# Expert weight and token tiles fetched by register-addressed block DMAs on the sync queue, with new pacing rules for the GpSimd gathers and scatters

A Trainium2 kernel in Tile, reviewed for correctness before it was run.

## The reference

~~~python
import numpy as np
import jax
import jax.numpy as jnp
def _softmax(x, axis=-1):
    return jax.nn.softmax(x, axis=axis)
def _gelu(x):
    return jax.nn.gelu(x, approximate=True)
def _silu(x):
    return jax.nn.silu(x)
def _sigmoid(x):
    return jax.nn.sigmoid(x)
def _layernorm(x, axis=-1, eps=1e-05):
    m = jnp.mean(x, axis=axis, keepdims=True)
    v = jnp.var(x, axis=axis, keepdims=True)
    return (x - m) / jnp.sqrt(v + eps)
def _scatter_add(tgt, idx, src, axis=0):
    return tgt.at[idx].add(src)
def _segment_sum(src, seg, n):
    return jax.ops.segment_sum(src, seg, n)
kernel_name = 'mk_seq_postln_d1_jaxref_r8_889007'
def setup_inputs(seed: int=0):
    np.random.seed(seed)
    _w = jnp.asarray
    def _L0_attn_setup():
        import jax, jax.numpy as jnp
        import numpy as np
        D_MODEL = 128
        N_HEADS = 16
        LAMBDA = 0.5
        EPS = 1e-09
        key = jax.random.key(seed)
        ks = jax.random.split(key, 5)
        B, L, D = (2, 256, D_MODEL)
        scale = 1.0 / np.sqrt(D)
        return {'x': jax.random.normal(ks[0], (B, L, D), dtype=jnp.float32), 'Wq': jax.random.normal(ks[1], (D, D), dtype=jnp.float32) * scale, 'bq': jnp.zeros((D,), dtype=jnp.float32), 'Wk': jax.random.normal(ks[2], (D, D), dtype=jnp.float32) * scale, 'bk': jnp.zeros((D,), dtype=jnp.float32), 'Wv': jax.random.normal(ks[3], (D, D), dtype=jnp.float32) * scale, 'bv': jnp.zeros((D,), dtype=jnp.float32), 'Wo': jax.random.normal(ks[4], (D, D), dtype=jnp.float32) * scale, 'bo': jnp.zeros((D,), dtype=jnp.float32)}
    _L0_attn_in = _L0_attn_setup()
    def _L0_ffn_setup():
        import jax, jax.numpy as jnp
        import numpy as np
        JITTER_EPS = 0.01
        def phi_routing(logits, jitter_eps=JITTER_EPS):
            m, sel = jax.lax.top_k(logits, 2)
            T, E = logits.shape
            m1 = m[:, :1]
            factor1 = jnp.maximum(jnp.abs(logits), m1)
            mask1 = (m1 - logits) / factor1 > 2.0 * jitter_eps
            p1 = jax.nn.softmax(jnp.where(mask1, -jnp.inf, logits), axis=-1)
            mult1 = jnp.take_along_axis(p1, sel[:, :1], axis=-1)
            m2 = m[:, 1:2]
            factor2 = jnp.maximum(jnp.abs(logits), m2)
            mask2 = (m2 - logits) / factor2 > 2.0 * jitter_eps
            drop_top1 = jnp.arange(E)[None, :] == sel[:, :1]
            p2 = jax.nn.softmax(jnp.where(mask2 | drop_top1, -jnp.inf, logits), axis=-1)
            mult2 = jnp.take_along_axis(p2, sel[:, 1:2], axis=-1)
            return (jnp.concatenate([mult1, mult2], axis=-1), sel)
        key = jax.random.key(seed)
        k = jax.random.split(key, 5)
        B, S, H, F, E = (1, 64, 128, 512, 8)
        return {'hidden_states': jax.random.normal(k[0], (B, S, H), jnp.float32), 'gate_w': jax.random.normal(k[1], (E, H), jnp.float32) * 0.02, 'w1': jax.random.normal(k[2], (E, F, H), jnp.float32) * 0.02, 'w2': jax.random.normal(k[3], (E, H, F), jnp.float32) * 0.02, 'w3': jax.random.normal(k[4], (E, F, H), jnp.float32) * 0.02}
    _L0_ffn_in = _L0_ffn_setup()
    _d = {'L0_attn_x': _L0_attn_in['x'], 'L0_attn_Wq': _L0_attn_in['Wq'], 'L0_attn_bq': _L0_attn_in['bq'], 'L0_attn_Wk': _L0_attn_in['Wk'], 'L0_attn_bk': _L0_attn_in['bk'], 'L0_attn_Wv': _L0_attn_in['Wv'], 'L0_attn_bv': _L0_attn_in['bv'], 'L0_attn_Wo': _L0_attn_in['Wo'], 'L0_attn_bo': _L0_attn_in['bo'], 'L0_ffn_gate_w': _L0_ffn_in['gate_w'], 'L0_ffn_w1': _L0_ffn_in['w1'], 'L0_ffn_w2': _L0_ffn_in['w2'], 'L0_ffn_w3': _L0_ffn_in['w3']}
    _x0 = _d['L0_attn_x']
    _d['L0_attn_x'] = jax.random.normal(jax.random.fold_in(jax.random.key(seed), 1), (16, 512, 128), dtype=_x0.dtype)
    del _x0
    return _d
def reference(L0_attn_x, L0_attn_Wq, L0_attn_bq, L0_attn_Wk, L0_attn_bk, L0_attn_Wv, L0_attn_bv, L0_attn_Wo, L0_attn_bo, L0_ffn_gate_w, L0_ffn_w1, L0_ffn_w2, L0_ffn_w3):
    def _L0_attn_ref(x, Wq, bq, Wk, bk, Wv, bv, Wo, bo):
        import jax, jax.numpy as jnp
        import numpy as np
        D_MODEL = 128
        N_HEADS = 16
        LAMBDA = 0.5
        EPS = 1e-09
        B, L, D = x.shape
        H = N_HEADS
        dk = D // H
        def heads(y):
            return y.reshape(B, L, H, dk).transpose(0, 2, 1, 3)
        Q = heads(x @ Wq.T + bq)
        K = heads(x @ Wk.T + bk)
        V = heads(x @ Wv.T + bv)
        scores = jnp.einsum('bhqd,bhkd->bhqk', Q, K) / jnp.sqrt(jnp.float32(dk))
        probs = jax.nn.softmax(scores, axis=-1)
        intervened = probs.at[:, :, :, 0].set(0.0)
        denom = jnp.clip(intervened.sum(axis=-1, keepdims=True), 1e-09, None)
        intervened = intervened / denom
        combined = probs + LAMBDA * (intervened - probs)
        attn_out = jnp.einsum('bhqk,bhkd->bhqd', combined, V)
        attn_out = attn_out.transpose(0, 2, 1, 3).reshape(B, L, D)
        return attn_out @ Wo.T + bo
    def _L0_ffn_ref(hidden_states, gate_w, w1, w2, w3):
        import jax, jax.numpy as jnp
        import numpy as np
        JITTER_EPS = 0.01
        def phi_routing(logits, jitter_eps=JITTER_EPS):
            m, sel = jax.lax.top_k(logits, 2)
            T, E = logits.shape
            m1 = m[:, :1]
            factor1 = jnp.maximum(jnp.abs(logits), m1)
            mask1 = (m1 - logits) / factor1 > 2.0 * jitter_eps
            p1 = jax.nn.softmax(jnp.where(mask1, -jnp.inf, logits), axis=-1)
            mult1 = jnp.take_along_axis(p1, sel[:, :1], axis=-1)
            m2 = m[:, 1:2]
            factor2 = jnp.maximum(jnp.abs(logits), m2)
            mask2 = (m2 - logits) / factor2 > 2.0 * jitter_eps
            drop_top1 = jnp.arange(E)[None, :] == sel[:, :1]
            p2 = jax.nn.softmax(jnp.where(mask2 | drop_top1, -jnp.inf, logits), axis=-1)
            mult2 = jnp.take_along_axis(p2, sel[:, 1:2], axis=-1)
            return (jnp.concatenate([mult1, mult2], axis=-1), sel)
        B, S, H = hidden_states.shape
        E = w1.shape[0]
        x = hidden_states.reshape(-1, H)
        logits = x @ gate_w.T
        routing_weights, selected = phi_routing(logits)
        T = x.shape[0]
        wte = jnp.zeros((T, E), x.dtype).at[jnp.arange(T)[:, None], selected].add(routing_weights)
        out = jnp.zeros_like(x)
        for e in range(E):
            h = jax.nn.silu(x @ w1[e].T) * (x @ w3[e].T)
            out = out + wte[:, e:e + 1] * (h @ w2[e].T)
        return out.reshape(B, S, H)
    x = L0_attn_x
    x = _layernorm(x + _L0_attn_ref(x, L0_attn_Wq, L0_attn_bq, L0_attn_Wk, L0_attn_bk, L0_attn_Wv, L0_attn_bv, L0_attn_Wo, L0_attn_bo), axis=-1)
    x = _layernorm(x + _L0_ffn_ref(x, L0_ffn_gate_w, L0_ffn_w1, L0_ffn_w2, L0_ffn_w3), axis=-1)
    return x
_drawn_inputs = setup_inputs
def setup_inputs(seed=0):
    import zlib
    import numpy as np
    out = dict(_drawn_inputs(seed))
    spreads = {'L0_attn_bq': (0.0, 0.756),
     'L0_attn_bk': (0.0, 0.8),
     'L0_attn_bv': (0.0, 0.1),
     'L0_attn_bo': (0.0, 0.1)}
    factors = {'L0_ffn_gate_w': 3.968, 'L0_ffn_w1': 3.481, 'L0_ffn_w2': 3.463, 'L0_ffn_w3': 3.464}
    for name, (base, spread) in spreads.items():
        noise = np.random.default_rng([zlib.crc32(name.encode()), seed]).standard_normal(out[name].shape)
        drawn = base * np.exp(spread * noise) if base else spread * noise
        out[name] = jnp.asarray(drawn.astype(out[name].dtype))
    for name, factor in factors.items():
        out[name] = (out[name] * factor).astype(out[name].dtype)
    return out
~~~

## The kernel before

This version passed the check below.

~~~python
import math
from contextlib import ExitStack
import concourse.bass as bass
import concourse.tile as tile
from concourse import mybir
from concourse._compat import with_exitstack
from concourse.masks import make_identity
F32 = mybir.dt.float32
F32R = mybir.dt.float32r
BF16 = mybir.dt.bfloat16
AF = mybir.ActivationFunctionType
ALU = mybir.AluOpType
AX = mybir.AxisListType
P = 128
NHEADS = 16
DK = 8
NG = 4
HR = 32
NPC = 3
HV = 32
GROUPS = (3, 4, 4, 3, 2)
SPG = max(GROUPS)
BIG = 3.0e38
LEAD = 20
LN_EPS = 1e-5
DEN_MIN = 1e-9
JITTER2 = 0.02
@with_exitstack
def post_ln_layer(
    ctx: ExitStack,
    tc: tile.TileContext,
    x: bass.AP,
    wqT: bass.AP,
    bq: bass.AP,
    wkT: bass.AP,
    bk: bass.AP,
    wvT: bass.AP,
    bv: bass.AP,
    woT: bass.AP,
    bo: bass.AP,
    gateT: bass.AP,
    w1T: bass.AP,
    w2T: bass.AP,
    w3T: bass.AP,
    out: bass.AP,
):
    nc = tc.nc
    B, L, D = x.shape
    E, F = w1T.shape[1], w1T.shape[2]
    NT = L // P
    NFC = F // P
    SCALE = 1.0 / math.sqrt(DK)
    assert D == P and L == 512 and NT == 4
    const = ctx.enter_context(tc.tile_pool(name="const", bufs=1))
    work = ctx.enter_context(tc.tile_pool(name="work", bufs=2))
    small = ctx.enter_context(tc.tile_pool(name="small", bufs=2))
    ps = ctx.enter_context(tc.tile_pool(name="ps", bufs=1, space=bass.MemoryType.PSUM))
    group = ctx.enter_context(tc.tile_pool(name="group", bufs=3))
    dram = ctx.enter_context(tc.tile_pool(name="dram", bufs=2, space=bass.MemoryType.DRAM))
    banks = ps.tile([P, 8, 512], F32, name="banks")
    SCORES, MAXIMA, HIDDEN, ELSE, AV = 0, 2, 4, 6, 7
    freed = {k: 0 for k in range(AV)}
    held = []
    shared = [True]
    dealt = [0]
    def age(*ks):
        return min(dealt[0] - freed[k] if k in freed else -1 for k in ks)
    def take(k):
        del freed[k]
        return k
    def release(*ks):
        for k in ks:
            assert k not in freed
            freed[k] = dealt[0]
    def take_pair(home):
        if shared[0] and (home != HIDDEN or AV in freed):
            home = max((SCORES, MAXIMA, HIDDEN), key=lambda k: age(k, k + 1))
        k = home
        return take(k), take(k + 1)
    def pair(ks):
        return banks[:, ks[0] : ks[1] + 1, :]
    def one(dtype=F32):
        def worth(k):
            return age(k, k ^ 1) - 800 if k < ELSE else min(age(k), 800)
        k = max((k for k in sorted(freed) if shared[0] or k >= ELSE), key=worth)
        held.append(take(k))
        bank = banks[:, k, :]
        return bank if dtype == F32 else bank.bitcast(dtype)
    def mm(out, lhsT, rhs, start=True, stop=True):
        nc.tensor.matmul(out, lhsT, rhs, start=start, stop=stop)
        dealt[0] += 2 * rhs.shape[-1]
    class Counted:
        ISSUE = 150
        walked = 0
        def __getattr__(self, name):
            op = getattr(nc.vector, name)
            def counted(*args, **kwargs):
                wide = max(a[:].free_size() for a in args if hasattr(a, "shape"))
                self.walked += wide + self.ISSUE
                return op(*args, **kwargs)
            return counted
    dve = Counted()
    def turned(out, src, identity):
        nc.tensor.transpose(out, src, identity)
        dealt[0] += P
    ident = const.tile([P, P], F32, name="ident")
    make_identity(nc, ident)
    xts = {}
    def load_x(b):
        xt = work.tile([P, NT, D], F32, tag="xt", name=f"xt{b}", bufs=3)
        nc.sync.dma_start(xt, x[b].rearrange("(p t) d -> p t d", t=NT))
        xts[b] = xt
    load_x(0)
    dense = const.tile([P, 4, D], F32, name="dense")
    for i, w in enumerate((wqT, wkT, wvT, woT)):
        nc.sync.dma_start(dense[:, i, :], w)
    gate = const.tile([P, E], F32, name="gate")
    nc.sync.dma_start(gate, gateT)
    bvb = const.tile([P, D], F32, name="bvb")
    nc.sync.dma_start(bvb, bv.partition_broadcast(P))
    bob = const.tile([P, D], F32, name="bob")
    nc.sync.dma_start(bob, bo.partition_broadcast(P))
    bqk = const.tile([P, 2], F32, name="bqk")
    for i, bias in enumerate((bq, bk)):
        nc.sync.dma_start(bqk[:, i : i + 1], bias.rearrange("(d o) -> d o", o=1))
    NOPS = 3
    qts, kts, mts = [], [], []
    for i in range(NOPS):
        qts.append(const.tile([P, 2, L], F32R, name=f"qt{i}"))
        kts.append(const.tile([P, 2, L], F32R, name=f"kt{i}"))
        mts.append(const.tile([P, 2, L], BF16, name=f"mt{i}"))
    ones_b = const.tile([P, P], BF16, name="ones_b")
    nc.gpsimd.memset(ones_b, 1.0)
    ident_b = const.tile([P, P], BF16, name="ident_b")
    dve.tensor_copy(ident_b, ident)
    keymask = const.tile([P, 1], F32, name="keymask")
    dve.memset(keymask, 1.0)
    dve.memset(keymask[0:1, :], 0.0)
    vaugs = []
    for i in range(2):
        va = const.tile([P, NT, NHEADS, HV], F32, name=f"vaug{i}")
        nc.gpsimd.memset(va, 0.0)
        nc.gpsimd.memset(va[:, :, :, 16:18], 2.0)
        dve.tensor_scalar(
            va[:, 0, :, 17:18], va[:, 0, :, 17:18], keymask, None, ALU.mult
        )
        vaugs.append(va)
    revidx = const.tile([P, E], F32, name="revidx")
    for e in range(E):
        dve.memset(revidx[:, e : e + 1], float(E - e))
    mhalf = const.tile([P, NT], F32, name="mhalf")
    dve.memset(mhalf, -0.5)
    WROW = 2 * F + NFC * D
    wcat = dram.tile([E * P, WROW], F32, name="wcat")
    def concat_weights():
        rows = wcat.rearrange("(e p) c -> p e c", p=P)
        nc.sync.dma_start(rows[:, :, 0:F], w1T)
        nc.sync.dma_start(rows[:, :, F : 2 * F], w3T)
        nc.sync.dma_start(rows[:, :, 2 * F : WROW], w2T.rearrange("p e c d -> p e (c d)"))
    def tiles_of(cap):
        return 2 * cap // P + E - 1
    CAP = SPG * L
    JT = CAP // P
    KT = tiles_of(CAP)
    before = const.tile([P, P], F32, name="before")
    nc.gpsimd.memset(before, 1.0)
    nc.gpsimd.affine_select(
        before, before, pattern=[[1, P]], compare_op=ALU.is_gt, fill=0.0, base=0,
        channel_multiplier=-1,
    )
    zeros = const.tile([P, 512], F32, name="zeros")
    nc.gpsimd.memset(zeros, 0.0)
    ones = const.tile([P, P], F32, name="ones")
    nc.gpsimd.memset(ones, 1.0)
    ones8 = const.tile([P, E], F32, name="ones8")
    dve.memset(ones8, 1.0)
    zero8 = const.tile([P, E], F32, name="zero8")
    dve.memset(zero8, 0.0)
    edge = const.tile([P, JT], F32, name="edge")
    for j in range(JT):
        dve.memset(edge[:, j : j + 1], float(j * P))
    kidx = const.tile([P, KT], F32, name="kidx")
    for k in range(KT):
        dve.memset(kidx[:, k : k + 1], float(k))
    pidx_i = const.tile([P, 1], mybir.dt.int32, name="pidx_i")
    nc.gpsimd.iota(pidx_i, pattern=[[0, 1]], base=0, channel_multiplier=1)
    pidx = const.tile([P, 1], F32, name="pidx")
    dve.tensor_copy(pidx, pidx_i)
    def transposed(dst, src_tiles):
        for t, s in enumerate(src_tiles):
            turned(dst[:, t * P : (t + 1) * P], s, ident)
    def layernorm(dst, z, tag):
        st = small.tile([P, NT, 6], F32, tag="lnst", name=f"lnst{tag}")
        mv = small.tile([P, NT, 2], F32, tag="lnmv", name=f"lnmv{tag}")
        for t in range(NT):
            dve.bn_stats(st[:, t, :], z[:, t, :])
            if t % 2 == 1:
                yield None
        for t in range(NT):
            dve.bn_aggr(mv[:, t, :], st[:, t, :])
        rs = small.tile([P, NT], F32, tag="lnrs", name=f"lnrs{tag}")
        dve.tensor_scalar_add(rs, mv[:, :, 1], LN_EPS)
        nc.gpsimd.tensor_tensor(rs, rs, mhalf, ALU.pow)
        yield None
        yield None
        off = small.tile([P, NT], F32, tag="lnoff", name=f"lnoff{tag}")
        dve.scalar_tensor_tensor(off, mv[:, :, 0], -1.0, rs, ALU.mult, ALU.mult)
        for t in range(NT):
            nc.scalar.activation(
                dst[:, t, :], z[:, t, :], AF.Identity, bias=off[:, t : t + 1],
                scale=rs[:, t : t + 1],
            )
    ONE = "one"
    PAIR = "pair"
    TURN = "turn"
    NOW = "now"
    SCORE = 680
    qkrows, xTs, vas, xbs, nms, oTs = {}, {}, {}, {}, {}, {}
    def project(b):
        xt = xts[b]
        yield ONE
        pt = one()
        transposed(pt, [xt[:, t, :] for t in range(NT)])
        xT = work.tile([P, L], F32, tag="xT", name=f"xT{b}", bufs=3)
        nc.scalar.copy(xT, pt)
        xTs[b] = xT
        qkrows[b] = [
            dram.tile([NHEADS, HR, L], F32, tag=f"{n}row", name=f"{n}row{b}") for n in "qk"
        ]
        for i, rows in enumerate(qkrows[b]):
            yield ONE
            qk = one()
            mm(qk, dense[:, i, :], xT)
            hi = work.tile([P, L], F32R, tag=f"hi{i}", name=f"hi{i}_{b}", bufs=1)
            nc.scalar.activation(hi, qk, AF.Identity, bias=bqk[:, i : i + 1])
            lo = work.tile([P, L], F32R, tag=f"lo{i}", name=f"lo{i}_{b}", bufs=1)
            dve.scalar_tensor_tensor(
                lo, qk, bqk[:, i : i + 1], hi.bitcast(F32), ALU.add, ALU.subtract
            )
            for r, src in enumerate(((hi, lo, lo, hi), (hi, lo, hi, lo))[i]):
                nc.sync.dma_start(rows[:, DK * r : DK * r + DK, :], src.bitcast(F32))
    def values(b):
        yield ONE
        xt, xT = xts.pop(b), xTs.pop(b)
        xb = work.tile([P, NT, D], F32, tag="xb", name=f"xb{b}", bufs=3)
        nc.gpsimd.tensor_tensor(
            xb, xt, bob.unsqueeze(1).to_broadcast([P, NT, D]), ALU.add
        )
        va = vaugs[b % 2]
        pv = one()
        for t in range(NT):
            mm(pv[:, t * D : (t + 1) * D], xT[:, t * P : (t + 1) * P], dense[:, 2, :])
        dve.tensor_tensor(
            va[:, :, :, 0:DK],
            pv.rearrange("p (t h d) -> p t h d", t=NT, d=DK),
            bvb.rearrange("p (h d) -> p h d", d=DK).unsqueeze(1).to_broadcast([P, NT, NHEADS, DK]),
            ALU.add,
        )
        nc.gpsimd.tensor_copy(va[:, 1:NT, :, DK : 2 * DK], va[:, 1:NT, :, 0:DK])
        dve.tensor_scalar(
            va[:, 0, :, DK : 2 * DK], va[:, 0, :, 0:DK], keymask, None, ALU.mult
        )
        xbs[b], vas[b] = xb, va
    def operands(b, half):
        return tuple(o[(2 * b + half) % NOPS] for o in (qts, kts, mts))
    def load_operands(b, half):
        for o, rows in zip(operands(b, half), qkrows[b]):
            nc.sync.dma_start(
                o.bitcast(F32),
                rows[8 * half : 8 * half + 8, :, :].rearrange("(s j) r l -> (j r) s l", j=4),
            )
    def maxima(b, n):
        half, s, t, m = n // 16, n // 8 % 2, n // 2 % 4, 1 - n % 2
        qt, kt, _ = operands(b, half)
        if n % 16 == 0:
            nms[b, half] = small.tile([P, NT, 2, 4], F32, tag="nm", name=f"nm{b}_{half}")
        ks = take_pair(MAXIMA)
        pm = pair(ks)
        for u in range(2):
            at = slice(HR * (2 * m + u), HR * (2 * m + u + 1))
            nc.tensor.matmul(
                pm[:, u, :], qt[at, s, t * P : (t + 1) * P], kt[at, s, :], start=True, stop=True
            )
        dealt[0] += SCORE // 2
        return ks, nms[b, half][:, t, s, 2 * m : 2 * m + 2]
    def reduce_maxima(ks, nm):
        dve.tensor_reduce(nm, pair(ks), AX.X, ALU.max, negate=True)
        release(*ks)
    def put_maxima(b, half):
        yield NOW
        nm = nms.pop((b, half)).rearrange("p t s j -> p t j s")
        pc = small.tile([P, NT, 4, NPC, 2], BF16, tag="pc", name=f"pc{b}_{half}")
        for r in range(NPC):
            dve.tensor_copy(pc[:, :, :, r, :], nm)
            if r < NPC - 1:
                rest = small.tile([P, NT, 4, 2], F32, tag="rest", name=f"rest{b}_{half}_{r}")
                dve.tensor_tensor(rest, nm, pc[:, :, :, r, :], ALU.subtract)
                nm = rest
        yield ONE
        n = 8 * NPC
        pm = one(BF16)
        for t in range(NT):
            turned(
                pm[0:n, t * P : (t + 1) * P],
                pc[:, t, :, :, :].rearrange("p j r s -> p (j r s)"), ident_b,
            )
        mT = work.tile([n, L], BF16, tag="mT", name=f"mT{b}_{half}", bufs=1)
        nc.scalar.copy(mT, pm[0:n, 0:L])
        mt = operands(b, half)[2]
        for j in range(4):
            nc.sync.dma_start(
                mt[HR * j : HR * j + NPC, :, :], mT[2 * NPC * j : 2 * NPC * (j + 1), :]
            )
    exs = {}
    def scores(b, n):
        g, c, m = n // 8, n // 2 % 4, n % 2
        qt, kt, mt = operands(b, g // 2)
        ks = take_pair(SCORES)
        pc = pair(ks)
        for first in (True, False):
            for u in range(2):
                at = HR * (2 * m + u)
                if first:
                    nc.tensor.matmul(
                        pc[:, u, :], ones_b[at : at + NPC, :], mt[at : at + NPC, g % 2, :],
                        start=True, stop=False,
                    )
                else:
                    nc.tensor.matmul(
                        pc[:, u, :], kt[at : at + HR, g % 2, c * P : (c + 1) * P],
                        qt[at : at + HR, g % 2, :], start=False, stop=True,
                    )
            if first:
                yield
        dealt[0] += SCORE // 2
        yield ks
    def exponentials(b, n, ks):
        ex = work.tile([P, 2, L], F32, tag="ex", name=f"ex{b}_{n}", bufs=4)
        nc.scalar.activation(ex, pair(ks), AF.Exp, scale=SCALE)
        release(*ks)
        exs[b, n] = ex
    def weighted(b, n):
        g, c = n // 8, n // 2 % 4
        av, ex = banks[:, AV, :], (exs.pop((b, n)), exs.pop((b, n + 1)))
        for j in range(4):
            nc.tensor.matmul(
                av[32 * j : 32 * j + 32, :], vas[b][:, c, 4 * g + j, :], ex[j // 2][:, j % 2, :],
                start=(c == 0), stop=(c == NT - 1),
            )
        dealt[0] += 2 * L
        if c == NT - 1:
            oT = work.tile([P, L], F32, tag="oT", name=f"oT{b}_{g}", bufs=5)
            nc.scalar.copy(oT, av)
            oTs[b, g] = oT
    def after_attention(b, grp):
        at = work.tile([P, NT, D], F32, tag="at", name=f"at{b}", bufs=1)
        aw = work.tile([P, NT, NHEADS, 18], F32, tag="aw", name=f"aw{b}", bufs=1)
        for t in range(NT):
            yield ONE
            po = one()
            transposed(po, [oTs[b, g][:, t * P : (t + 1) * P] for g in range(NG)])
            nc.scalar.copy(aw[:, t, :, :], po.rearrange("p (h r) -> p h r", r=HV)[:, :, 0:18])
        yield None
        n = NT * NHEADS
        heads = aw.rearrange("p t h r -> p (t h) r")
        dve.scalar_tensor_tensor(
            heads[:, :, 17], heads[:, :, 16], DEN_MIN, heads[:, :, 17], ALU.mult, ALU.max
        )
        den = small.tile([P, n, 2], F32, tag="den", name=f"den{b}")
        dve.reciprocal(den, heads[:, :, 16:18])
        yield None
        both = work.tile([P, n, 2, DK], F32, tag="both", name=f"both{b}", bufs=1)
        dve.tensor_tensor(
            both,
            heads[:, :, 0:16].rearrange("p h (s d) -> p h s d", d=DK),
            den.unsqueeze(3).to_broadcast([P, n, 2, DK]),
            ALU.mult,
        )
        nc.gpsimd.tensor_tensor(
            at.rearrange("p t (h d) -> p (t h) d", d=DK), both[:, :, 0, :], both[:, :, 1, :], ALU.add
        )
        yield None
        yield ONE
        pa = one()
        transposed(pa, [at[:, t, :] for t in range(NT)])
        aT = work.tile([P, L], F32, tag="aT", name=f"aT{b}", bufs=1)
        nc.scalar.copy(aT, pa)
        yield ONE
        pa = one()
        for t in range(NT):
            mm(pa[:, t * D : (t + 1) * D], aT[:, t * P : (t + 1) * P], dense[:, 3, :])
        z = work.tile([P, NT, D], F32, tag="z", name=f"z{b}")
        dve.tensor_tensor(
            z, pa.rearrange("p (t d) -> p t d", d=D), xbs.pop(b), ALU.add
        )
        yield None
        x1 = work.tile([P, NT, D], F32, tag="x1", name=f"x1_{b}")
        yield from layernorm(x1, z, f"a{b}")
        nc.sync.dma_start(grp.x1[b - grp.first], x1.rearrange("p t d -> p (t d)"))
        yield ONE
        px = one()
        transposed(px, [x1[:, t, :] for t in range(NT)])
        x1T = work.tile([P, L], F32, tag="x1T", name=f"x1T{b}", bufs=1)
        nc.scalar.copy(x1T, px)
        yield from route(b, x1, x1T, grp)
        if b == grp.first + grp.size - 1:
            yield None
            yield from plan(grp)
            ready.append(grp)
    class Group:
        def __init__(self, g):
            self.g, self.size, self.first = g, GROUPS[g], sum(GROUPS[:g])
            self.cap = self.size * L
            self.tiles = tiles_of(self.cap)
            self.puts = f"puts{g}"
            self.xg = xgs[g % 2][0 : E * self.cap, :]
            self.yg = dram.tile([KT * P, D], F32, tag="yg", name=f"yg{g}")[0 : self.tiles * P, :]
            self.x1 = dram.tile([SPG, P, NT * D], F32, tag="x1d", name=f"x1d{g}", bufs=3)
            self.wts = group.tile([P, SPG, 2, NT], F32, tag="wts", name=f"wts{g}")
            self.rank = group.tile([P, SPG, 2, NT], F32, tag="rk", name=f"rk{g}")
            self.oh = group.tile([P, SPG, 2 * NT, E], F32, tag="oh", name=f"oh{g}")
            self.count = zero8
            self.last = False
    xgs = []
    for i in range(2):
        xgs.append(dram.tile([E * CAP, D], F32, name=f"xg{i}", bufs=1))
    CLEARS = 8
    def clear(i, part):
        rows = E * CAP // CLEARS
        wide = rows * D // P
        nc.sync.dma_start(
            xgs[i][part * rows : (part + 1) * rows, :]
            .rearrange("(p r) d -> p (r d)", p=P).rearrange("p (n c) -> p n c", c=512),
            zeros.unsqueeze(1).to_broadcast([P, wide // 512, 512]),
        )
    def route(b, x1, x1T, grp):
        i = b - grp.first
        yield ONE
        pg = one()
        for t in range(NT):
            mm(pg[:, t * E : (t + 1) * E], x1T[:, t * P : (t + 1) * P], gate)
        lg = small.tile([P, 2, NT, E], F32, tag="lg", name=f"lg{b}")
        nc.scalar.copy(lg[:, 0, :, :], pg[:, 0 : NT * E].rearrange("p (t e) -> p t e", e=E))
        mx = small.tile([P, 2, NT], F32, tag="mx", name=f"mx{b}")
        oh = grp.oh[:, i, :, :].rearrange("p (s t) e -> p s t e", s=2)
        ix = small.tile([P, 2, NT], F32, tag="ix", name=f"ix{b}")
        wide = [P, NT, E]
        for s in range(2):
            yield None
            if s == 1:
                dve.scalar_tensor_tensor(
                    lg[:, 1, :, :], oh[:, 0, :, :], -BIG, lg[:, 0, :, :], ALU.mult, ALU.add
                )
            dve.tensor_reduce(mx[:, s, :], lg[:, s, :, :], AX.X, ALU.max)
            eq = small.tile(wide, F32, tag="eq", name=f"eq{b}_{s}")
            dve.tensor_tensor(
                eq, lg[:, s, :, :], mx[:, s, :].unsqueeze(2).to_broadcast(wide), ALU.is_equal
            )
            dve.tensor_tensor(eq, eq, revidx.unsqueeze(1).to_broadcast(wide), ALU.mult)
            dve.tensor_reduce(ix[:, s, :], eq, AX.X, ALU.max)
            dve.tensor_tensor(
                oh[:, s, :, :], eq, ix[:, s, :].unsqueeze(2).to_broadcast(wide), ALU.is_equal
            )
        yield None
        ab = small.tile(wide, F32, tag="ab", name=f"ab{b}")
        dve.scalar_tensor_tensor(
            ab, lg[:, 0, :, :], -1.0, lg[:, 0, :, :], ALU.mult, ALU.max
        )
        fac = small.tile([P, 2, NT, E], F32, tag="fac", name=f"fac{b}")
        for s in range(2):
            dve.tensor_tensor(
                fac[:, s, :, :], ab, mx[:, s, :].unsqueeze(2).to_broadcast(wide), ALU.max
            )
        yield None
        dif = small.tile([P, 2 * NT, E], F32, tag="dif", name=f"dif{b}")
        dve.tensor_tensor(
            dif,
            mx.rearrange("p s t -> p (s t)").unsqueeze(2).to_broadcast([P, 2 * NT, E]),
            lg.rearrange("p s t e -> p (s t) e"),
            ALU.subtract,
        )
        keep = small.tile([P, 2 * NT, E], F32, tag="keep", name=f"keep{b}")
        dve.scalar_tensor_tensor(
            keep, fac.rearrange("p s t e -> p (s t) e"), JITTER2, dif, ALU.mult, ALU.is_ge
        )
        ez = small.tile([P, 2 * NT, E], F32, tag="ez", name=f"ez{b}")
        nc.scalar.activation(ez, dif, AF.Exp, scale=-1.0)
        yield None
        dve.tensor_tensor(ez, ez, keep, ALU.mult)
        sm = small.tile([P, 2 * NT], F32, tag="sm", name=f"sm{b}")
        dve.tensor_reduce(sm, ez, AX.X, ALU.add)
        dve.reciprocal(sm, sm)
        dve.scalar_tensor_tensor(
            ez, oh.rearrange("p s t e -> p (s t) e"), 0.5,
            sm.unsqueeze(2).to_broadcast([P, 2 * NT, E]), ALU.mult, ALU.mult,
        )
        dve.tensor_reduce(
            grp.wts[:, i, :, :], ez.rearrange("p (s t) e -> p s t e", s=2), AX.X, ALU.add
        )
        sel = small.tile(wide, F32, tag="sel", name=f"sel{b}")
        dve.tensor_tensor(sel, oh[:, 0, :, :], oh[:, 1, :, :], ALU.add)
        yield ONE
        flat = sel.rearrange("p t e -> p (t e)")
        n = NT * E
        pk = one()
        mm(pk[:, 0:n], before, flat)
        mm(pk[:, n : 2 * n], ones, flat)
        pre = small.tile([P, 2, NT, E], F32, tag="pre", name=f"pre{b}")
        nc.scalar.copy(pre, pk[:, 0 : 2 * n].rearrange("p (s t e) -> p s t e", s=2, e=E))
        yield None
        rank = small.tile([P, NT + 1, E], F32, tag="rank", name=f"rank{b}")
        dve.tensor_copy(rank[:, 0, :], grp.count)
        for t in range(NT):
            dve.tensor_tensor(
                rank[:, t + 1, :], rank[:, t, :], pre[:, 1, t, :], ALU.add
            )
        grp.count = rank[:, NT, :]
        full = small.tile(wide, F32, tag="full", name=f"full{b}")
        dve.tensor_tensor(
            full, rank[:, 0:NT, :], pre[:, 0, :, :], ALU.add
        )
        yield None
        own = small.tile([P, 2, NT, E], F32, tag="own", name=f"own{b}")
        for s in range(2):
            dve.tensor_tensor(own[:, s, :, :], oh[:, s, :, :], full, ALU.mult)
        dve.tensor_reduce(grp.rank[:, i, :, :], own, AX.X, ALU.add)
        slot = small.tile([P, 2, NT], F32, tag="slot", name=f"slot{b}")
        dve.tensor_scalar(
            slot, ix, -float(grp.cap), float(E * grp.cap), ALU.mult, ALU.add
        )
        sloti = small.tile([P, 2, NT], mybir.dt.int32, tag="sloti", name=f"sloti{b}")
        dve.tensor_tensor(sloti, slot, grp.rank[:, i, :, :], ALU.add)
        for t in range(NT):
            yield None
            for s in range(2):
                put = nc.gpsimd.indirect_dma_start(
                    out=grp.xg, out_offset=bass.IndirectOffsetOnAxis(ap=sloti[:, s, t : t + 1], axis=0),
                    in_=x1[:, t, :], in_offset=None,
                    bounds_check=E * grp.cap - 1, oob_is_err=True,
                )
                tc.declare_no_dep(put.ins, group=grp.puts, reason="rows of different tokens")
                tc.add_to_no_dep_group(grp.puts, put.ins)
    def plan(grp):
        g, I32 = grp.g, mybir.dt.int32
        JT, KT = grp.cap // P, grp.tiles
        full = small.tile([P, E, JT], F32, tag="pl_full", name=f"pl_full{g}")
        dve.tensor_tensor(
            full, grp.count.unsqueeze(2).to_broadcast([P, E, JT]),
            edge[:, 0:JT].unsqueeze(1).to_broadcast([P, E, JT]), ALU.is_gt,
        )
        num = small.tile([P, E], F32, tag="pl_num", name=f"pl_num{g}")
        dve.tensor_reduce(num, full, AX.X, ALU.add)
        end = small.tile([P, E], F32, tag="pl_end", name=f"pl_end{g}")
        dve.tensor_tensor_scan(end, ones8, num, 0.0, ALU.mult, ALU.add)
        yield None
        past = small.tile([P, KT, E], F32, tag="pl_past", name=f"pl_past{g}")
        wide = [P, KT, E]
        dve.tensor_tensor(
            past, kidx[:, 0:KT].unsqueeze(2).to_broadcast(wide), end.unsqueeze(1).to_broadcast(wide), ALU.is_ge
        )
        ek = small.tile([P, KT], F32, tag="pl_ek", name=f"pl_ek{g}")
        dve.tensor_reduce(ek, past, AX.X, ALU.add)
        dve.tensor_tensor(past, past, num.unsqueeze(1).to_broadcast(wide), ALU.mult)
        jk = small.tile([P, KT], F32, tag="pl_jk", name=f"pl_jk{g}")
        dve.tensor_reduce(jk, past, AX.X, ALU.add)
        dve.tensor_tensor(jk, kidx[:, 0:KT], jk, ALU.subtract)
        yield None
        dve.tensor_scalar_min(ek, ek, float(E - 1))
        dve.tensor_scalar_min(jk, jk, float(JT - 1))
        grp.wrow = group.tile([P, KT], I32, tag="wrow", name=f"wrow{g}")
        dve.tensor_scalar(grp.wrow, ek, float(P), pidx, ALU.mult, ALU.add)
        dve.tensor_scalar(jk, jk, float(P), pidx, ALU.mult, ALU.add)
        grp.xrow = group.tile([P, KT], I32, tag="xrow", name=f"xrow{g}")
        dve.scalar_tensor_tensor(grp.xrow, ek, float(grp.cap), jk, ALU.mult, ALU.add)
        first = small.tile([P, E], F32, tag="pl_first", name=f"pl_first{g}")
        dve.tensor_tensor(first, end, num, ALU.subtract)
        dve.tensor_scalar_mul(first, first, float(P))
        n = grp.size * 2 * NT
        yield None
        base = small.tile([P, n, E], F32, tag="pl_base", name=f"pl_base{g}")
        dve.tensor_tensor(
            base, grp.oh[:, 0 : grp.size, :, :].rearrange("p i q e -> p (i q) e"),
            first.unsqueeze(1).to_broadcast([P, n, E]), ALU.mult,
        )
        back = small.tile([P, n], F32, tag="pl_back", name=f"pl_back{g}")
        dve.tensor_reduce(back, base, AX.X, ALU.add)
        grp.yrow = group.tile([P, SPG, 2, NT], I32, tag="yrow", name=f"yrow{g}")
        dve.tensor_tensor(
            grp.yrow[:, 0 : grp.size, :, :].rearrange("p i s t -> p (i s t)"), back,
            grp.rank[:, 0 : grp.size, :, :].rearrange("p i s t -> p (i s t)"), ALU.add,
        )
    def fetch(grp, k):
        g = grp.g
        ws = work.tile([P, WROW], F32, tag="ws", name=f"ws{g}_{k}", bufs=6)
        nc.gpsimd.indirect_dma_start(
            out=ws, out_offset=None, in_=wcat,
            in_offset=bass.IndirectOffsetOnAxis(ap=grp.wrow[:, k : k + 1], axis=0),
            bounds_check=E * P - 1, oob_is_err=True,
        )
        xs = work.tile([P, D], F32, tag="xs", name=f"xs{g}_{k}", bufs=3)
        nc.gpsimd.indirect_dma_start(
            out=xs, out_offset=None, in_=grp.xg,
            in_offset=bass.IndirectOffsetOnAxis(ap=grp.xrow[:, k : k + 1], axis=0),
            bounds_check=E * grp.cap - 1, oob_is_err=True,
        )
        return ws, xs
    def experts(grp):
        g, KT = grp.g, grp.tiles
        got, xsTs, hTs = {}, {}, {}
        def up(k, s, ks):
            for c in range(NFC):
                if c == NFC // 2:
                    yield None
                f = s * F + c * P
                mm(banks[:, ks[s], c * P : (c + 1) * P], got[k][0][:, f : f + P], xsTs[k])
        def activate(k, ks):
            th = work.tile([P, 512], F32, tag="th", name=f"th{g}_{k}", bufs=2)
            nc.scalar.activation(th, banks[:, ks[0], :], AF.Tanh, scale=0.5)
            hT = work.tile([P, 512], F32, tag="hT", name=f"hT{g}_{k}", bufs=3)
            def before():
                dve.scalar_tensor_tensor(th, th, 1.0, banks[:, ks[0], :], ALU.add, ALU.mult)
                release(ks[0])
            def beside():
                dve.tensor_tensor(hT, th, banks[:, ks[1], :], ALU.mult)
                release(ks[1])
                hTs[k] = hT
            late.append(before)
            return beside
        def down_and_turn(j, k):
            pt = one()
            yx = work.tile([P, 2, D], F32, tag="yx", name=f"yx{g}_{k}", bufs=4)
            lo, hi = 0 if j >= 0 else 1, 2 if k < KT else 1
            if k < KT:
                turned(pt[:, D : 2 * D], got[k][1], ident)
                xsTs[k] = yx[:, 1, :]
            if j >= 0:
                while j not in hTs:
                    late.pop(0)()
                ws, hT = got.pop(j)[0], hTs.pop(j)
                for c in range(NFC):
                    mm(
                        pt[:, 0:D], hT[:, c * P : (c + 1) * P],
                        ws[:, 2 * F + c * D : 2 * F + (c + 1) * D],
                        start=(c == 0), stop=(c == NFC - 1),
                    )
            nc.scalar.copy(
                yx[:, lo:hi, :], pt[:, lo * D : hi * D].rearrange("p (s d) -> p s d", d=D)
            )
            if j >= 0:
                nc.sync.dma_start(grp.yg[j * P : (j + 1) * P, :], yx[:, 0, :])
        for k in range(AHEAD):
            got[k] = fetch(grp, k)
        for _ in range(WAIT):
            yield TURN
        yield ONE
        down_and_turn(-1, 0)
        for k in range(KT + 2):
            grp.last = k >= KT - 1
            if k < KT:
                yield PAIR
                ks = take_pair(HIDDEN)
                yield from up(k, 0, ks)
                beside = activate(k, ks)
            if k > 1 or k + 1 < KT:
                yield ONE
                down_and_turn(k - 2, k + 1)
            if k < KT:
                yield None
                yield from up(k, 1, ks)
                late.append(beside)
                if k + AHEAD < KT:
                    got[k + AHEAD] = fetch(grp, k + AHEAD)
    def finish(grp, i):
        b = grp.first + i
        yield None
        yt = work.tile([P, 2, NT, D], F32, tag="yt", name=f"yt{b}", bufs=1)
        for t in range(NT):
            yield None
            for s in range(2):
                nc.gpsimd.indirect_dma_start(
                    out=yt[:, s, t, :], out_offset=None, in_=grp.yg,
                    in_offset=bass.IndirectOffsetOnAxis(ap=grp.yrow[:, i, s, t : t + 1], axis=0),
                    bounds_check=grp.tiles * P - 1, oob_is_err=True,
                )
        for _ in range(spare[0]):
            yield None
        xr = work.tile([P, NT, D], F32, tag="xr", name=f"xr{b}", bufs=1)
        nc.sync.dma_start(xr.rearrange("p t d -> p (t d)"), grp.x1[i])
        z = work.tile([P, NT, D], F32, tag="z", name=f"z2_{b}")
        for t in range(NT):
            w = grp.wts[:, i, :, t : t + 1]
            dve.scalar_tensor_tensor(
                z[:, t, :], yt[:, 0, t, :], w[:, 0, :], xr[:, t, :], ALU.mult, ALU.add
            )
            dve.scalar_tensor_tensor(
                z[:, t, :], yt[:, 1, t, :], w[:, 1, :], z[:, t, :], ALU.mult, ALU.add
            )
            if t % 2 == 1:
                yield None
        y = work.tile([P, NT, D], F32, tag="y", name=f"y{b}", bufs=1)
        yield from layernorm(y, z, f"f{b}")
        nc.sync.dma_start(out[b].rearrange("(p t) d -> p t d", t=NT), y)
    ready, finishing, late = [], [], []
    spare = [3]
    UNITS = 32
    FULL = 2400
    EASE = 2300
    PATIENCE = 3
    WAIT = 8
    AHEAD = 3
    CHAIN = 32
    BASE = 1450
    TILE = 12 * 2 * P + P
    grps, active, begun, finals, running = {}, [], {}, [], []
    class Steps:
        def __init__(self, gen):
            self.gen, self.last = gen, None
            self.more()
        def of(self, grp):
            self.grp, self.left = grp, grp.tiles * TILE
            after = grp.first + grp.size + (GROUPS[grp.g + 1] if grp.g + 1 < len(GROUPS) else 0)
            self.until = UNITS * after + CHAIN + WAIT - 2
            return self
        def more(self):
            self.need = next(self.gen, "end")
            while held:
                release(held.pop())
            return self.need != "end"
    def start(turn, gen):
        begun.setdefault(turn, []).append(gen)
    def call(f, *args):
        yield None
        f(*args)
    for b in range(B):
        at = UNITS * b
        if b > 0:
            start(at - UNITS + 5, call(load_operands, b, 0))
            start(at - UNITS + 20, call(load_operands, b, 1))
            start(at - UNITS + 3, values(b))
        if b > 1:
            start(at - 2 * UNITS + 8, call(load_x, b))
            start(at - 2 * UNITS + 22, project(b))
    start(-LEAD + 1, call(load_x, 1))
    start(-LEAD + 4, project(1))
    start(-LEAD + 8, values(0))
    for part in range(CLEARS):
        start(-8 + 5 * part, call(clear, 0, part))
        start(2 * UNITS + 8 * part, call(clear, 1, part))
    start(UNITS + 16, call(concat_weights))
    def everything():
        for gen in (project(0),):
            gen = Steps(gen)
            while gen.more():
                pass
        for half in range(2):
            load_operands(0, half)
        turn, last_final, carry, served = -LEAD, -UNITS, 0, dve.walked
        end = UNITS * B
        while turn < end + 2 or active or running or finishing or ready or late:
            b, n = divmod(turn, UNITS)
            now, ahead = 0 <= turn < end, turn + LEAD < end
            if turn == end + 2:
                release(AV)
            before_turn = dealt[0]
            served = min(served + EASE, dve.walked)
            shared[0] = turn >= end + 2 or all(gen.need == TURN for gen in running)
            if now:
                unit = scores(b, n)
                next(unit)
            if ahead:
                pm = maxima(*divmod(turn + LEAD, UNITS))
            if now:
                exponentials(b, n, next(unit))
            if ahead:
                reduce_maxima(*pm)
                if (turn + LEAD) % 16 == 15:
                    gen = put_maxima((turn + LEAD) // UNITS, (turn + LEAD) % UNITS // 16)
                    active.insert(0, Steps(gen))
            while late:
                late.pop(0)()
            active.extend(Steps(gen) for gen in begun.pop(turn, []))
            if n == 2 and 0 < b <= B:
                g = next(g for g in range(len(GROUPS)) if b <= sum(GROUPS[: g + 1]))
                if g not in grps:
                    grps[g] = Group(g)
                active.append(Steps(after_attention(b - 1, grps[g])))
            if finishing and (turn - last_final >= UNITS - 10 or turn >= end):
                if not any(gen in active for gen in finals):
                    finals.append(Steps(finishing.pop(0)))
                    active.append(finals[-1])
                    last_final = turn
            if ready and all(gen.grp.last for gen in running) and len(running) < 2:
                grp = ready.pop(0)
                running.append(Steps(experts(grp)).of(grp))
            gen = next((gen for gen in active if gen.need == ONE), None)
            order = [gen] if gen else []
            order += [gen for gen in active if gen.need != ONE]
            for gen in order:
                if gen.last is None:
                    gen.last = turn
                if gen.need in (ONE, NOW) or dve.walked - served < FULL or turn - gen.last > PATIENCE:
                    gen.last = turn
                    if not gen.more():
                        active.remove(gen)
            if n % 2 == 1 and 1 < turn <= end + 1:
                weighted(*divmod(turn - 3, UNITS))
            for gen in running:
                if gen.need == TURN:
                    gen.more()
            if running:
                gen = running[0]
                goal = gen.left / max(gen.until - turn, 1)
                if turn >= end and gen.grp.g == len(GROUPS) - 1:
                    goal = TILE // 2
                    spare[0] = 6 if finishing else 0
                elif turn < end:
                    goal += BASE
                carry += goal
            else:
                carry = 0
            while running and dealt[0] - before_turn < carry:
                gen, at = running[0], dealt[0]
                if gen.need == TURN:
                    break
                if gen.need == PAIR and (not shared[0] or len(freed) < 6):
                    while late:
                        late.pop(0)()
                if not gen.more():
                    running.pop(0)
                    finishing.extend(finish(gen.grp, i) for i in range(gen.grp.size))
                gen.left -= dealt[0] - at
            carry = max(-600, min(600, carry - dealt[0] + before_turn))
            turn += 1
    with tc.manual_schedule(
        engines={mybir.EngineType.PE, mybir.EngineType.DVE, mybir.EngineType.Activation}
    ):
        everything()
def kernel(**inputs):
    import numpy as np
    import concourse.bacc as bacc
    from concourse.bass_utils import run_bass_kernel_spmd
    def lay(a, *perm):
        a = np.asarray(a)
        return np.ascontiguousarray(a.transpose(perm) if perm else a)
    g = {k: np.asarray(v) for k, v in inputs.items()}
    E, F, D = g["L0_ffn_w1"].shape
    laid = {
        "x": lay(g["L0_attn_x"]),
        "wqT": lay(g["L0_attn_Wq"], 1, 0), "bq": lay(g["L0_attn_bq"]),
        "wkT": lay(g["L0_attn_Wk"], 1, 0), "bk": lay(g["L0_attn_bk"]),
        "wvT": lay(g["L0_attn_Wv"], 1, 0), "bv": lay(g["L0_attn_bv"]),
        "woT": lay(g["L0_attn_Wo"], 1, 0), "bo": lay(g["L0_attn_bo"]),
        "gateT": lay(g["L0_ffn_gate_w"], 1, 0),
        "w1T": lay(g["L0_ffn_w1"], 2, 0, 1),
        "w2T": lay(g["L0_ffn_w2"].reshape(E, D, F // P, P), 3, 0, 2, 1),
        "w3T": lay(g["L0_ffn_w3"], 2, 0, 1),
    }
    nc = bacc.Bacc("TRN2", target_bir_lowering=False, num_devices=1)
    arrays, args = {}, []
    for name, a in laid.items():
        arrays[f"in_{name}"] = a
        args.append(
            nc.dram_tensor(f"in_{name}", a.shape, mybir.dt.from_np(a.dtype), kind="ExternalInput").ap()
        )
    args.append(nc.dram_tensor("out_0", laid["x"].shape, F32, kind="ExternalOutput").ap())
    with tile.TileContext(nc) as tc:
        post_ln_layer(tc, *args)
    r = run_bass_kernel_spmd(nc, [arrays], core_ids=[0])
    return r.results[0]["out_0"]
~~~

## The change

Each expert tile needs 128 consecutive rows of `wcat` and of `grp.xg`, so the two indirect gathers in `fetch` become plain block DMAs on `nc.sync` whose start rows come from registers. `plan` stores only the two start rows per tile, interleaved in `grp.rows`, and `fetch` loads them for four tiles at a time. GpSimd is left with the row scatters of `route` and the row gathers of `finish`. The new `POOL` and `REST` steps issue at most one of these per turn and exempt waiting steps from the DVE throttle.

~~~diff
--- before.py
+++ after.py
@@ -200,9 +200,9 @@
             dve.bn_aggr(mv[:, t, :], st[:, t, :])
         rs = small.tile([P, NT], F32, tag="lnrs", name=f"lnrs{tag}")
         dve.tensor_scalar_add(rs, mv[:, :, 1], LN_EPS)
         nc.gpsimd.tensor_tensor(rs, rs, mhalf, ALU.pow)
-        yield None
+        yield REST
         yield None
         off = small.tile([P, NT], F32, tag="lnoff", name=f"lnoff{tag}")
         dve.scalar_tensor_tensor(off, mv[:, :, 0], -1.0, rs, ALU.mult, ALU.mult)
         for t in range(NT):
@@ -213,8 +213,10 @@
     ONE = "one"
     PAIR = "pair"
     TURN = "turn"
     NOW = "now"
+    POOL = "pool"
+    REST = "rest"
     SCORE = 680
     qkrows, xTs, vas, xbs, nms, oTs = {}, {}, {}, {}, {}, {}
     def project(b):
         xt = xts[b]
@@ -530,10 +532,10 @@
         )
         sloti = small.tile([P, 2, NT], mybir.dt.int32, tag="sloti", name=f"sloti{b}")
         dve.tensor_tensor(sloti, slot, grp.rank[:, i, :, :], ALU.add)
         for t in range(NT):
-            yield None
             for s in range(2):
+                yield POOL
                 put = nc.gpsimd.indirect_dma_start(
                     out=grp.xg, out_offset=bass.IndirectOffsetOnAxis(ap=sloti[:, s, t : t + 1], axis=0),
                     in_=x1[:, t, :], in_offset=None,
                     bounds_check=E * grp.cap - 1, oob_is_err=True,
@@ -566,13 +568,13 @@
         dve.tensor_tensor(jk, kidx[:, 0:KT], jk, ALU.subtract)
         yield None
         dve.tensor_scalar_min(ek, ek, float(E - 1))
         dve.tensor_scalar_min(jk, jk, float(JT - 1))
-        grp.wrow = group.tile([P, KT], I32, tag="wrow", name=f"wrow{g}")
-        dve.tensor_scalar(grp.wrow, ek, float(P), pidx, ALU.mult, ALU.add)
-        dve.tensor_scalar(jk, jk, float(P), pidx, ALU.mult, ALU.add)
-        grp.xrow = group.tile([P, KT], I32, tag="xrow", name=f"xrow{g}")
-        dve.scalar_tensor_tensor(grp.xrow, ek, float(grp.cap), jk, ALU.mult, ALU.add)
+        grp.rows = group.tile([P, 2 * KT], I32, tag="rows", name=f"rows{g}")
+        rows = grp.rows.rearrange("p (k s) -> p k s", s=2)
+        dve.tensor_scalar_mul(rows[:, :, 0], ek, float(P))
+        dve.tensor_scalar_mul(jk, jk, float(P))
+        dve.scalar_tensor_tensor(rows[:, :, 1], ek, float(grp.cap), jk, ALU.mult, ALU.add)
         first = small.tile([P, E], F32, tag="pl_first", name=f"pl_first{g}")
         dve.tensor_tensor(first, end, num, ALU.subtract)
         dve.tensor_scalar_mul(first, first, float(P))
         n = grp.size * 2 * NT
@@ -588,22 +590,30 @@
         dve.tensor_tensor(
             grp.yrow[:, 0 : grp.size, :, :].rearrange("p i s t -> p (i s t)"), back,
             grp.rank[:, 0 : grp.size, :, :].rearrange("p i s t -> p (i s t)"), ALU.add,
         )
+    FETCHES = 4
     def fetch(grp, k):
         g = grp.g
         ws = work.tile([P, WROW], F32, tag="ws", name=f"ws{g}_{k}", bufs=6)
-        nc.gpsimd.indirect_dma_start(
-            out=ws, out_offset=None, in_=wcat,
-            in_offset=bass.IndirectOffsetOnAxis(ap=grp.wrow[:, k : k + 1], axis=0),
-            bounds_check=E * P - 1, oob_is_err=True,
-        )
+        if k % FETCHES == 0:
+            why = "plan() clamps both"
+            n = min(2 * FETCHES, 2 * (grp.tiles - k))
+            _, at = nc.values_load_multi_w_load_instructions(
+                grp.rows[0:1, 2 * k : 2 * k + n], engines=[mybir.EngineType.SP], min_val=0,
+                max_val=E * CAP, skip_runtime_bounds_check_because=why,
+            )
+            grp.at = [
+                nc.s_assert_within(
+                    r, 0, (E * grp.cap - P) if i % 2 else (E - 1) * P,
+                    skip_runtime_bounds_check_because=why,
+                )
+                for i, r in enumerate(at)
+            ]
+        wat, xat = grp.at[k % FETCHES * 2 : k % FETCHES * 2 + 2]
+        nc.sync.dma_start(ws, wcat[bass.ds(wat, P), :])
         xs = work.tile([P, D], F32, tag="xs", name=f"xs{g}_{k}", bufs=3)
-        nc.gpsimd.indirect_dma_start(
-            out=xs, out_offset=None, in_=grp.xg,
-            in_offset=bass.IndirectOffsetOnAxis(ap=grp.xrow[:, k : k + 1], axis=0),
-            bounds_check=E * grp.cap - 1, oob_is_err=True,
-        )
+        nc.sync.dma_start(xs, grp.xg[bass.ds(xat, P), :])
         return ws, xs
     def experts(grp):
         g, KT = grp.g, grp.tiles
         got, xsTs, hTs = {}, {}, {}
@@ -671,20 +681,19 @@
                 if k + AHEAD < KT:
                     got[k + AHEAD] = fetch(grp, k + AHEAD)
     def finish(grp, i):
         b = grp.first + i
-        yield None
         yt = work.tile([P, 2, NT, D], F32, tag="yt", name=f"yt{b}", bufs=1)
         for t in range(NT):
-            yield None
             for s in range(2):
+                yield POOL
                 nc.gpsimd.indirect_dma_start(
                     out=yt[:, s, t, :], out_offset=None, in_=grp.yg,
                     in_offset=bass.IndirectOffsetOnAxis(ap=grp.yrow[:, i, s, t : t + 1], axis=0),
                     bounds_check=grp.tiles * P - 1, oob_is_err=True,
                 )
         for _ in range(spare[0]):
-            yield None
+            yield REST
         xr = work.tile([P, NT, D], F32, tag="xr", name=f"xr{b}", bufs=1)
         nc.sync.dma_start(xr.rearrange("p t d -> p (t d)"), grp.x1[i])
         z = work.tile([P, NT, D], F32, tag="z", name=f"z2_{b}")
         for t in range(NT):
@@ -783,9 +792,9 @@
                 g = next(g for g in range(len(GROUPS)) if b <= sum(GROUPS[: g + 1]))
                 if g not in grps:
                     grps[g] = Group(g)
                 active.append(Steps(after_attention(b - 1, grps[g])))
-            if finishing and (turn - last_final >= UNITS - 10 or turn >= end):
+            if finishing and (turn - last_final >= UNITS - 16 or turn >= end):
                 if not any(gen in active for gen in finals):
                     finals.append(Steps(finishing.pop(0)))
                     active.append(finals[-1])
                     last_final = turn
@@ -794,13 +803,16 @@
                 running.append(Steps(experts(grp)).of(grp))
             gen = next((gen for gen in active if gen.need == ONE), None)
             order = [gen] if gen else []
             order += [gen for gen in active if gen.need != ONE]
+            put = None
             for gen in order:
+                if gen.need == POOL and put:
+                    continue
                 if gen.last is None:
                     gen.last = turn
-                if gen.need in (ONE, NOW) or dve.walked - served < FULL or turn - gen.last > PATIENCE:
-                    gen.last = turn
+                if gen.need in (ONE, NOW, POOL, REST) or dve.walked - served < FULL or turn >= end or turn - gen.last > PATIENCE:
+                    gen.last, put = turn, put or gen.need == POOL
                     if not gen.more():
                         active.remove(gen)
             if n % 2 == 1 and 1 < turn <= end + 1:
                 weighted(*divmod(turn - 3, UNITS))
~~~

## The check

The check is the build for the chip, then a run in the instruction-level simulator with its race detector on. The run must end, and the outputs must be finite and agree with the reference within bounds. The ways it can end:

A. it passes
B. a data race: two accesses to the same memory (SBUF, PSUM or DRAM) that nothing orders, a PSUM bank conflict among them
C. a semaphore race: a wait that different increments can meet, or an increment or clear that is not ordered with a wait and can change what the wait sees
D. deadlock or hang: instructions wait on each other for ever, whether the build finds the cycle, the simulator stops, or the run times out
E. NaN or inf turns up in an output or on the way
F. wrong values: finite, but they differ from the reference by more than the check allows
G. a read of memory that was never written or still holds another tile's data, or an access out of bounds
H. the build refuses the kernel: no space, an operand or instruction that the hardware rules do not allow, or a check of the builder such as low-precision accumulation
I. the chip stops the program with an error

## The review, before the run

**Addresses.** The old rows were `ek*P + pidx` and `ek*cap + jk*P + pidx`. The new start rows are the same without `pidx`, and `bass.ds(.., P)` puts row base+p on partition p, so the layout is unchanged. `ek` is clamped to 7, so `wat` is at most 896 and the slice ends at 1024 = `E*P`. `jk` is clamped to `JT-1`, so `xat` is at most `E*cap-P` and the slice ends at `E*cap`. For surplus tiles `jk` is `k` minus the tile total, which is never negative. All values are integers of at most 16384, exact in fp32. `max_val=E*CAP` covers them, and `s_assert_within` narrows even entries to weights and odd entries to tokens, matching the `s=2` interleave.

**Load batches.** Tile counts are 31, 39, 39, 31 and 23. A load happens when `k % 4 == 0`; the last one takes `n = 6` at k = 28, 36 or 20. `k % FETCHES * 2` then indexes 0, 2 and 4, all inside the list. `grp.at` belongs to the group, so two groups in `running` do not overwrite each other. Fetches are in order of `k`, so each batch is used before it is replaced.

**Ordering of `grp.rows`.** DVE writes it in `plan` and SP reads partition 0. The group joins `ready` only after `plan` has been traced, so Tile sees the write first. The pool has `bufs=3`.

**`wcat` and `xg`.** `concat_weights` is traced at turn 48 and group 0's experts come after turn 98. Within a group, the earlier batch precedes the later one in `active` and wins the `POOL` step, so every scatter is traced before `ready.append(grp)`. Group g+2 reuses the buffer of group g. With f its first batch, its scatters come no earlier than about turn 32f+58, while group g aims to end at 32f+38 and makes its last fetch some iterations sooner. This relies on Tile treating a register offset as covering the asserted range, which the narrowed bounds allow.

**Slots.** When a new group starts at `k = KT-1`, `ws` holds at most KT-3, KT-2 and KT-1 plus three new tiles, which is six of six. In steady state it is five. `xs` needs at most three of three. These counts are as before the change. `yt`, `xr` and `y` have one slot each, but a new final begins only when no final is active. `x1` has two slots, and batch b+2 writes its tile long after batch b's eight scatters, even with contention.

**Pacing loop.** `put` is reset every turn; a skipped `POOL` generator stays in `active` and proceeds later. Each generator has a bounded eight such steps, so none starves. `REST` is always granted. Neither touches `freed`, `held` or `late`, so the PSUM bank bookkeeping keeps its invariants: score and maxima pairs are released in their own turn, and `held` empties at every `more()`. Removing the first `yield None` in `finish` is harmless, since the generators are created only after all `yg` writes are traced.

**HWDGE rules.** These are plain fp32 copies without cast, accumulate or transpose, so the sync queue may issue them (the Trainium skill, "DMA: Bandwidth & Descriptors"). With 128 rows of 6144 bytes, descriptor counts are far from the limit that page gives.

**Least trusted place.** `manual_schedule` covers PE, DVE and Activation, not SP. Register loads depend only on `grp.rows`, so they may move ahead of DMAs waiting for a `ws` slot. If a whole group's loads moved up, 62 or 78 values could be live at once instead of 8 or 16, and register allocation could refuse the kernel. Batching by four helps only if the scheduler stays near program order. The keyword `skip_runtime_bounds_check_because` also cannot be confirmed from the code. The second doubt is dependency tracking of register-offset DRAM reads against the no-dep group of scatters.

Chances: A 69%, B 6%, C 1%, D 5%, E 1%, F 4%, G 2%, H 11%, I 1%.

Forecast: A

## The result

The version passed the check.

## An earlier try

An earlier version of this change deadlocked:

~~~text
DeadlockException: Deadlock detected!
Tile xr7_14360 (needed by I-14361, InstDMACopy from kernel.py::697) is waiting for a slot of tag 'xr' of pool 'work' (bufs=1); all of that tag's slots are held by xr6_13525.
Tile yt7_13782 (needed by I-13815, InstDMACopy from kernel.py::689) is waiting for a slot of tag 'yt' of pool 'work' (bufs=1); all of that tag's slots are held by yt6_13072.
Tile wts4_12542 (needed by I-13140, InstTensorReduce from kernel.py::100) is waiting for a slot of tag 'wts' of pool 'group' (bufs=3); all of that tag's slots are held by wts1_2615, wts2_5902, wts3_9606.
Tile xs3_3_13254 (needed by I-13255, InstDMACopy from kernel.py::614) is waiting for a slot of tag 'xs' of pool 'work' (bufs=3); all of that tag's slots are held by xs3_0_13125, xs3_1_13129, xs3_2_13133.
If the tiles on a line above must be live at the same time, raise bufs= for their tag or give some of them another tag.
  line 878, in kernel: with tile.TileContext(nc) as tc:
~~~

From that version to this one:

~~~diff
--- before.py
+++ after.py
@@ -201,7 +201,7 @@
         rs = small.tile([P, NT], F32, tag="lnrs", name=f"lnrs{tag}")
         dve.tensor_scalar_add(rs, mv[:, :, 1], LN_EPS)
         nc.gpsimd.tensor_tensor(rs, rs, mhalf, ALU.pow)
-        yield None
+        yield REST
         yield None
         off = small.tile([P, NT], F32, tag="lnoff", name=f"lnoff{tag}")
         dve.scalar_tensor_tensor(off, mv[:, :, 0], -1.0, rs, ALU.mult, ALU.mult)
@@ -215,6 +215,7 @@
     TURN = "turn"
     NOW = "now"
     POOL = "pool"
+    REST = "rest"
     SCORE = 680
     qkrows, xTs, vas, xbs, nms, oTs = {}, {}, {}, {}, {}, {}
     def project(b):
@@ -681,7 +682,6 @@
                     got[k + AHEAD] = fetch(grp, k + AHEAD)
     def finish(grp, i):
         b = grp.first + i
-        yield None
         yt = work.tile([P, 2, NT, D], F32, tag="yt", name=f"yt{b}", bufs=1)
         for t in range(NT):
             for s in range(2):
@@ -692,7 +692,7 @@
                     bounds_check=grp.tiles * P - 1, oob_is_err=True,
                 )
         for _ in range(spare[0]):
-            yield None
+            yield REST
         xr = work.tile([P, NT, D], F32, tag="xr", name=f"xr{b}", bufs=1)
         nc.sync.dma_start(xr.rearrange("p t d -> p (t d)"), grp.x1[i])
         z = work.tile([P, NT, D], F32, tag="z", name=f"z2_{b}")
@@ -793,7 +793,7 @@
                 if g not in grps:
                     grps[g] = Group(g)
                 active.append(Steps(after_attention(b - 1, grps[g])))
-            if finishing and (turn - last_final >= UNITS - 10 or turn >= end):
+            if finishing and (turn - last_final >= UNITS - 16 or turn >= end):
                 if not any(gen in active for gen in finals):
                     finals.append(Steps(finishing.pop(0)))
                     active.append(finals[-1])
@@ -806,12 +806,12 @@
             order += [gen for gen in active if gen.need != ONE]
             put = None
             for gen in order:
-                if gen.need == POOL and put and not (turn >= end and put == gen):
+                if gen.need == POOL and put:
                     continue
                 if gen.last is None:
                     gen.last = turn
-                if gen.need in (ONE, NOW, POOL) or dve.walked - served < FULL or turn >= end or turn - gen.last > PATIENCE:
-                    gen.last, put = turn, gen if gen.need == POOL else put
+                if gen.need in (ONE, NOW, POOL, REST) or dve.walked - served < FULL or turn >= end or turn - gen.last > PATIENCE:
+                    gen.last, put = turn, put or gen.need == POOL
                     if not gen.more():
                         active.remove(gen)
             if n % 2 == 1 and 1 < turn <= end + 1:
~~~

## Which parts matter

Each of these was run through the same check:

- the change without its part at lines 204 to 204 (from `yield None`) of the kernel before: passed the check

## Why

**Slots that outlive a group.** The earlier try shows one place that was at risk. `wts` is `group.tile(... tag="wts")` from a pool with `bufs=3`, so group 4 needs the slot of group 1. Group 1 covers batches 3 to 6 (`GROUPS = (3, 4, 4, 3, 2)`), and its last reader is `finish` of batch 6, through `w = grp.wts[:, i, :, t : t + 1]`.

The first write of `wts4` is the `tensor_reduce` into `grp.wts` in `route` of batch 14, I-13140 in the message. The tile `xr6_13525` is numbered later, and the DVE operations of `finish` for batch 6 come after it in the code. In code order the waiter stood before the reads that would have freed the slot.

Both are DVE work, and `tc.manual_schedule` fixes DVE to the written order. DVE therefore stopped at I-13140 and never reached those reads. `xr7` and `yt7` waited for `xr6` and `yt6`, which the same reads hold. The `xs` line is most likely a consequence too: its transposes are on PE, also in written order, and PE soon needs banks that DVE frees.

**What moved the readers forward.** Before its first use of `wts`, `finish` in the earlier try took one `yield None`, eight `yield POOL` and three `yield None`. A `None` step can wait up to four turns behind the `FULL` throttle (`turn - gen.last > PATIENCE`), so this is about 12 to 25 turns, more when scatters contend. The passing version takes eight `POOL` and three `REST` steps, about 11 turns without contention.

The spacing between finals also fell from `UNITS - 10` (22 turns) to `UNITS - 16` (16 turns). By that clause alone, the fourth final of a group may start 48 turns after the first rather than 66. The clause `not any(gen in active for gen in finals)` can hold it longer.

The change to the `put` test did nothing here. A generator occurs once in `order`, so the old `put == gen` could not be true at that test.

The run with `yield None` restored in `layernorm` passed, so that `REST` is not needed. The removed `yield None`, the `REST` in `finish` and the spacing were not run apart.

The order is pacing, not structure. Nothing in the code makes `route` of group g+3 wait for the finals of group g. A slower `finish` or a longer group could bring the deadlock back.

**Register addresses.** Clamps on `ek` and `jk` keep `wat` at most 896 and `xat` at most `E*cap - P`, so 128 rows always fit. Dropping `pidx` is right because `bass.ds(wat, P)` supplies the row within the block. `n = min(2 * FETCHES, 2 * (grp.tiles - k))` matters at the tail: with 39 tiles, k = 36 would otherwise ask for columns 72 to 79 of 78. The run ended with right values and no out-of-bounds report.

**Data ordering.** `rows` is written by DVE before `ready.append(grp)`, and Tile orders SP's register loads after it. The `xg` and `wcat` reads follow their writers in the trace. The race detector found nothing, so Tile's handling of register-offset DRAM reads sufficed here. The build accepted the loads, which closes the doubt about register pressure for this size only.

## On a chip

The simulator pass does not show whether the block DMAs on the sync queue are faster than the indirect gathers. The runtime bounds check is skipped (`skip_runtime_bounds_check_because=why`), so on a chip the arithmetic and the clamps in `plan` are what keep the addresses in range. This rests on the code.

## The review in hindsight

The forecast was right, its address and tail-batch arguments hold, and the run bore out its `xg` conclusion. The step that carried it was tracing the start rows to their clamps and the tile counts to the list index.

It has a real gap. Under slots it wrote "`yt`, `xr` and `y` have one slot each, but a new final begins only when no final is active", and for the group pool only "The pool has `bufs=3`", said of `rows`. It never followed `wts` from the last `finish` of group g to the first `route` of group g+3, though DVE runs in written order.

The code offered the numbers: `finish` went from four gather steps to eight, and `UNITS - 10` became `UNITS - 16`. These show that the finals' pace was under pressure. The "Pacing loop" paragraph checked starvation, PSUM banks and the removed `yield None` against the `yg` writes, but not slots. Its `xg` argument also rests on the experts' target turn, 32f+38, which it rightly called an aim; `goal` is only a pace, so that argument gives no bound.

## What to carry to other kernels

When a change alters the pacing of generators that write a manually ordered queue, list every tile shared across iterations. For each, check that the last reader of the old holder is traced before the first writer of the new one. One extra step per item can reverse that order when `bufs` equals the number of groups alive. When DMA addresses become register values, follow each clamp to the block's last row and check the size of the tail batch.
